# A change to a kernel

A Trainium2 kernel in raw Bass. Each change is traced through the code before it is run; then its result is given, and at the end why.

## The inputs

From the reference program:

~~~python
kernel_name = 'mk_gnn_preln_d1_gnn_r64_00b106'
_drawn_inputs = setup_inputs
def setup_inputs(seed: int=0):
    np.random.seed(seed)
    _w = jnp.asarray
    def _rec_inputs():
        import jax
        import jax.numpy as jnp
        _gk = jax.random.key(seed)
        x = -0.0003713 + 1 * jax.random.normal(jax.random.fold_in(_gk, 1), (100000, 128), jnp.float32)
        src = jax.random.randint(jax.random.fold_in(_gk, 2), (25000,), 0, 100000, jnp.int32)
        dst = jnp.minimum((100000 * jax.random.uniform(jax.random.fold_in(_gk, 3), (25000,)) ** 2.0).astype(jnp.int32), 99999)
        _o = jnp.argsort(dst, stable=True)
        src = src[_o]
        dst = dst[_o]
        return (x, src, dst)
    x, src, dst = _rec_inputs()
    def _L0_gnn_setup():
        import jax, jax.numpy as jnp
        import numpy as np
        N = 100000
        E = 15625
        D_IN = 128
        D_OUT = 128
        key = jax.random.key(seed)
        ks = jax.random.split(key, 6)
        ego_embedding = jax.random.normal(ks[0], (N, D_IN), dtype=jnp.float32)
        norm = jax.random.uniform(ks[1], (N, 1), dtype=jnp.float32)
        src = jax.random.randint(ks[2], (E,), 0, N, dtype=jnp.int32)
        dst = jax.random.randint(ks[3], (E,), 0, N, dtype=jnp.int32)
        s = 1.0 / np.sqrt(D_IN)
        W1 = jax.random.uniform(ks[4], (D_IN, D_OUT), dtype=jnp.float32, minval=-s, maxval=s)
        W2 = jax.random.uniform(ks[5], (D_IN, D_OUT), dtype=jnp.float32, minval=-s, maxval=s)
        return {'ego_embedding': ego_embedding, 'norm': norm, 'src': src, 'dst': dst, 'W1': W1, 'W2': W2}
    _L0_gnn_all = _L0_gnn_setup()
    _L0_gnn_in = {k: v for k, v in _L0_gnn_all.items() if k in ('W1', 'W2')}
    del _L0_gnn_all
    return {'x': x, 'src': src, 'dst': dst, 'L0_gnn_W1': _L0_gnn_in['W1'], 'L0_gnn_W2': _L0_gnn_in['W2']}
def setup_inputs(seed=0):
    import zlib
    import numpy as np
    out = dict(_drawn_inputs(seed))
    spreads = {}
    factors = {'L0_gnn_W2': 3.703}
    for name, (base, spread) in spreads.items():
        noise = np.random.default_rng([zlib.crc32(name.encode()), seed]).standard_normal(out[name].shape)
        drawn = base * np.exp(spread * noise) if base else spread * noise
        out[name] = jnp.asarray(drawn.astype(out[name].dtype))
    for name, factor in factors.items():
        out[name] = (out[name] * factor).astype(out[name].dtype)
    return out
~~~

## The kernel

This version passes the check below. Parts that the changes do not touch are left out, as marked.

~~~python
from contextlib import ExitStack
import numpy as np
import concourse.bass as bass
from concourse import mybir
ALU = mybir.AluOpType
ACT = mybir.ActivationFunctionType
AX = mybir.AxisListType
F32 = mybir.dt.float32
F16 = mybir.dt.float16
BF16 = mybir.dt.bfloat16
I32 = mybir.dt.int32
P = 128
D = 128
EPS = 1e-5
NORM_MIN = 1e-12
SLOPE = 0.2
TD = 16
TE = 4
TS = TD + 2 * TE
NZ = 4
NQ = TD // 4
BUFS = 4
XBUFS = 12
UN = 12
class Step:
    def __init__(self, blk, r):
        self.blk, self.r = blk, r
    def __call__(self, d=0):
        return self.blk * UN + (self.r + d)
    def buf(self, d=0, n=BUFS):
        return (self.r + d) % n
    def dma(self, d=0, per=1, n=BUFS):
        return (self.blk * (UN // n) + ((self.r + d) // n + 1)) * (16 * per)
def gnn_preln_kernel(nc, x, src, dst, W1, W2, out):
    N = x.shape[0]
    E = src.shape[0]
    CH = P * TD
    STEPS = -(-N // CH)
    G = STEPS * TE
    assert G * P >= E and D == x.shape[1]
    LASTP = (N - (STEPS - 1) * CH) // TD
    assert (STEPS - 1) * CH + LASTP * TD == N
    Q = G // 2
    QW = 2 * P
    QF = E // QW
    QR = E - QF * QW
    assert QF == Q - 1 and 0 < QR < QW
    RW = G
    RL = E - (P - 1) * RW
    assert 0 < RL <= RW and 2 * RW + TE <= 512
    BEYOND = 1 << 17
    assert N < BEYOND
    PAD = float(1 << 20)
    AHEAD = 5
    LOOPS = (STEPS - 1 - AHEAD) // UN
    srcd = nc.dram_tensor("src_rows", [Q, QW], F32).ap()
    nfd = nc.dram_tensor("same_segment", [Q, QW], BF16).ap()
    GP = G * P
    CW = 4 * P
    padded = nc.dram_tensor("padded_edges", [2, GP], I32).ap()
    sdst = nc.dram_tensor("sorted_dst", [GP + 2, 1], I32).ap()
    ssrc = nc.dram_tensor("sorted_src", [GP + 2, 1], I32).ap()
    flagd = nc.dram_tensor("late_flag", [1, 1], I32).ap()
    lated = nc.dram_tensor("edge_rows", [Q * P, 2 * D], F32).ap()
    with ExitStack() as ctx:
        def sb(name, shape, dt=F32):
            return ctx.enter_context(nc.sbuf_tensor(name, shape, dt))
        def sem(name):
            return ctx.enter_context(nc.semaphore(name))
        def sems(name, n=BUFS):
            return [sem(f"{name}{i}") for i in range(n)]
        ident = sb("ident", [P, P])
# ... lines 73 to 77 left out
        xin = sb("xin", [P, BUFS, TD * D])
        ybuf = sb("ybuf", [P, BUFS, TD * D])
        xo = sb("xo", [P, 2, TD * D])
        ct = sb("ct", [P, 2, 4 * D])
        xs = sb("xs", [P, XBUFS, TE, D])
        xd = sb("xd", [P, XBUFS, TE, D])
        srow = sb("srow", [P, BUFS, TE * P])
        ge = sb("ge", [P, 2, 2, TE * P], F16)
        first = sb("first", [P, 1])
# ... lines 87 to 99 left out
        msg = sb("msg", [P, 2, TE * D])
        ye = sb("ye", [P, BUFS, TE * D])
        oe = sb("oe", [P, BUFS, TE, D])
# ... lines 103 to 107 left out
        bia = sb("bia", [P, 2, 2 * TE])
        ss = sb("ss", [P, BUFS, TD + TE])
        d2 = sb("d2", [P, TD + 3 * TE])
        dd = sb("dd", [P, TD + 3 * TE])
        rd = sb("rd", [P, 2, TD + 3 * TE])
        junk = sb("junk", [P, TD + TE, D], BF16)
        cjk = sb("cjk", [P, TE, RW], BF16)
        idx = sb("idx", [P, STEPS, 3, 2, 2], I32)
        idl = sb("idl", [P, Q, 2], I32)
        nd = sb("nd", [P, Q, 2])
        stage = sb("stage", [P, XBUFS, 2 * TE], I32)
        sstage = sb("sstage", [P, BUFS, TE], I32)
        lstage = sb("lstage", [P, 2, 2], I32)
        nf16 = sb("nf16", [Q, QW], BF16)
# ... lines 122 to 129 left out
        lrow = sb("lrow", [P, 2, 2 * D])
# ... lines 131 to 148 left out
        pt = ctx.enter_context(nc.psum_tensor("pt", [P, 2, 512], F32))
        pu = ctx.enter_context(nc.psum_tensor("pu", [P, 2, 512], F32))
        pe_s = ctx.enter_context(nc.psum_tensor("pe_s", [P, 512], F32))
        pe_d = ctx.enter_context(nc.psum_tensor("pe_d", [P, 512], F32))
        acc = ctx.enter_context(nc.psum_tensor("acc", [P, 512], F32))
        pe_x = ctx.enter_context(nc.psum_tensor("pe_x", [P, 512], F32))
        pe_m = pe_s
        sums = acc[:, 0:BUFS * (TD + TE)].rearrange("p (b t) -> p b t", b=BUFS)
# ... lines 157 to 181 left out
        s_flag = sem("s_flag")
# ... lines 183 to 208 left out
        out_stored = sems("out_stored")
# ... lines 210 to 222 left out
        msg_done = sem("msg_done")
        ye_done = sem("ye_done")
# ... lines 225 to 228 left out
        y_done = sem("y_done")
        sq_done = sem("sq_done")
        ss_done = sem("ss_done")
        d2_ready = sem("d2_ready")
        dd_ready = sem("dd_ready")
        rd_ready = sem("rd_ready")
        f_done = sem("f_done")
        z_done = sem("z_done")
        late_got = sems("late_got", 2)
        late_put = sem("late_put")
        lstaged = sem("lstaged")
        def steps(eng, do, last):
            for i in range(UN):
                do(Step(0, i), i)
            with eng.Fori(1, LOOPS) as blk:
                for r in range(UN):
                    do(Step(blk, r), None)
            for i in range(LOOPS * UN, last + 1):
                do(Step(LOOPS, i - LOOPS * UN), i)
        def has(i, d):
            return i is None or 0 <= i + d < STEPS
        def whole(n):
            return [(0, n // 16 * 16), (n // 16 * 16, n)] if n % 16 else [(0, n)]
        def chunk(t, s, i, d):
            if i is not None and i + d == STEPS - 1:
                return t[(STEPS - 1) * CH:N, :].rearrange("(p t) f -> p (t f)", t=TD), whole(LASTP)
            return t[bass.ds(s(d) * CH, CH), :].rearrange("(p t) f -> p (t f)", t=TD), whole(P)
        def more(i, d):
            return 16 * (len(whole(LASTP)) - 1) if i is not None and i + d == STEPS - 1 else 0
        block = ctx.enter_context(nc.Block())
        @block.sync
        def _(sp):
            sp.dma_start(w1[:], W1).then_inc(s_w, 16)
            sp.dma_start(w2[:], W2).then_inc(s_w, 16)
            sp.wait_ge(s_filled, 1)
            flat = lambda t, a, b, q: t[a:b].rearrange("(q w) -> q w", q=q)
            for row, shift in ((0, 0), (2, 1), (3, None)):
                rows_of = flat(src, 0, QF * QW, QF) if shift is None else flat(dst, shift, QF * QW + shift, QF)
                for lo, hi in whole(QF):
                    sp.dma_start(nat[lo:hi, row, :], rows_of[lo:hi]).then_inc(s_nat, 16)
            sp.dma_start(nat[1:QF, 1, :], flat(dst, QW - 1, QF * QW - 1, QF - 1)).then_inc(s_nat, 16)
            sp.dma_start(nat[0:1, 1, 1:QW], flat(dst, 0, QW - 1, 1)).then_inc(s_nat, 16)
# ... lines 271 to 274 left out
            for a, at in ((0, 0), (1, 1)):
                for lo, hi in ((0, 112), (112, P - 1)):
                    sp.dma_start(fdp[at + lo:at + hi, a, :], flat(dst, lo * RW, hi * RW, hi - lo)).then_inc(s_fd, 16)
            sp.dma_start(fdp[P - 1:P, 0, 0:RL], flat(dst, (P - 1) * RW, E, 1)).then_inc(s_fd, 16)
            sp.dma_start(fdp[0:1, 1, 0:RL], flat(dst, (P - 1) * RW, E, 1)).then_inc(s_fd, 16)
# ... lines 280 to 285 left out
            def load_srow(s, d):
                sp.dma_start(
                    srow[:, s.buf(d), :],
                    src_flat[bass.ds(s(d) * (TE * P), TE * P)].rearrange("(o w) -> o w", o=1).to_broadcast([P, TE * P]),
                ).then_inc(srow_loaded[s.buf(d)], 16)
            for i in range(3):
                load_srow(Step(0, 0), i)
            sp.wait_ge(s_late, 1)
            sp.dma_start(flagd, fli[:]).then_inc(s_flag, 16)
            def do(s, i):
                if has(i, 0):
                    if has(i, -4):
                        sp.wait_ge(f_done, s(-3))
                    src_rows, parts = chunk(x, s, i, 0)
                    for half, loaded in enumerate((x_loaded, x_loaded2)):
                        f = slice(half * TD * D // 2, (half + 1) * TD * D // 2)
                        for lo, hi in parts:
                            sp.dma_start(xin[lo:hi, s.buf(), f], src_rows[lo:hi, f]).then_inc(loaded[s.buf()], 16)
                    sp.dma_start(
                        same[:, s.buf(), :],
                        same_flat[bass.ds(s() * (TE * P), TE * P)].rearrange("(o w) -> o w", o=1).to_broadcast([P, TE * P]),
                    ).then_inc(same_loaded[s.buf()], 16)
                if has(i, 3):
                    if has(i, -1):
                        sp.wait_ge(ge_done, s())
                    load_srow(s, 3)
                if has(i, -4):
                    sp.wait_ge(f_done, s(-3))
                    dst_rows, parts = chunk(out, s, i, -4)
                    for lo, hi in parts:
                        sp.dma_start(dst_rows[lo:hi], xo[lo:hi, s.buf(-4, 2), :]).then_inc(out_stored[s.buf(-4)], 16)
                    sp.dma_start(lated[bass.ds(s(-4) * (2 * P), 2 * P), :].rearrange("(h p) w -> p h w", h=2),
                                 oe[:, s.buf(-4), :, :].rearrange("p (h t) f -> p h (t f)", h=2)
                                 ).then_inc(late_stored[s.buf(-4)], 16)
            steps(sp, do, STEPS + 3)
            for b in range(BUFS):
                n = len(range(b, STEPS, BUFS))
                sp.wait_ge(out_stored[b], 16 * n + (more(STEPS - 1, 0) if b == (STEPS - 1) % BUFS else 0))
                sp.wait_ge(late_stored[b], 16 * n)
        @block.gpsimd
        def _(pool):
            pool.memset(ident[:], 0.0).then_inc(s_zero, 1)
            pool.iota(iotai, pattern=[[1, QW]], base=0, channel_multiplier=0)
            pool.iota(rowi[:, 0:1], pattern=[[0, 1]], base=0, channel_multiplier=1).then_inc(s_iota, 1)
# ... lines 330 to 334 left out
            with pool.If(unsorted > 0):
                pool.wait_ge(u_begin, 1)
                for a, row in enumerate((0, 3)):
                    pool.dma_start(padded[a].rearrange("(q w) -> q w", q=Q), nat[:, row, :]).then_inc(u_pad, 16)
                pool.iota(cioi, pattern=[[1, CW]], base=0, channel_multiplier=0)
                pool.iota(place, pattern=[[0, 1]], base=0, channel_multiplier=1)
# ... lines 341 to 351 left out
                def load_chunk(c):
                    pool.dma_start(crowi, padded[0, bass.ds(c * CW, CW)].rearrange("(o w) -> o w", o=1)
                                   .to_broadcast([P, CW])).then_inc(u_row, 16)
# ... lines 355 to 360 left out
                def stage_group(g, b):
                    pool.tensor_copy(estage[:, b, :], ecol[:, bass.ds(g, 1), :].rearrange("p o c -> p (o c)")
                                     ).then_inc(u_staged, 1)
                def put_group(g, b, first=False, last=False):
                    if not first:
                        pool.wait_ge(u_put, g * 32)
                    pool.wait_ge(u_staged, g + 1)
                    if not last:
                        stage_group(g + 1, 1 - b)
                    for c, to in ((1, sdst), (2, ssrc)):
                        pool.indirect_dma_start(
                            out=to, out_offset=bass.IndirectOffsetOnAxis(ap=estage[:, b, 0:1], axis=0),
                            in_=estage[:, b, c:c + 1], in_offset=None, bounds_check=end_limit, oob_is_err=False,
                        ).then_inc(u_put, 16)
# ... lines 375 to 392 left out
            row_limit = pool.to_reg(N - 1)
            def gather(to, rows, index, limit, done):
                pool.indirect_dma_start(out=to, out_offset=None, in_=rows,
                                        in_offset=bass.IndirectOffsetOnAxis(ap=index, axis=0),
                                        bounds_check=limit, oob_is_err=False).then_inc(done, 16)
            def scatter(rows, index, done):
                pool.indirect_dma_start(out=out, out_offset=bass.IndirectOffsetOnAxis(ap=index, axis=0),
                                        in_=rows, in_offset=None,
                                        bounds_check=row_limit, oob_is_err=False).then_inc(done, 16)
            def stage_gather(s, d):
                pool.tensor_copy(stage[:, s.buf(d, XBUFS), :],
                                 idx[:, bass.ds(s(d), 1), 0:2, :, :].rearrange("p o a q h -> p (o a q h)")
                                 ).then_inc(staged, 1)
            def stage_scatter(s, d):
                pool.tensor_copy(sstage[:, s.buf(d), :],
                                 idx[:, bass.ds(s(d), 1), 2:3, :, :].rearrange("p o a q h -> p (o a q h)")
                                 ).then_inc(sstaged, 1)
            def gather_rows(s, i, d):
                b = s.buf(d, XBUFS)
                if has(i, d - XBUFS):
                    pool.wait_ge(relu_done, s(d - XBUFS + 1))
                    pool.wait_ge(f_done, s(d - XBUFS + 1))
                after = d - XBUFS + 1
                if has(i, after):
                    used = s.buf(after, XBUFS)
                    pool.wait_ge(xs_got[used], s.dma(after, TE, XBUFS))
                    pool.wait_ge(xd_got[used], s.dma(after, TE, XBUFS))
                pool.wait_ge(staged, s(d + 1))
                if has(i, d + 1):
# ... lines 422 to 430 left out
            def do(s, i):
                if has(i, AHEAD):
                    gather_rows(s, i, AHEAD)
                if has(i, -3):
                    b = s.buf(-3)
                    pool.wait_ge(f_done, s(-2))
                    pool.wait_ge(out_stored[b], s.dma(-3) + more(i, -3))
                    if has(i, -4):
                        pool.wait_ge(out_stored[s.buf(-4)], s.dma(-4))
                    if has(i, -6):
                        pool.wait_ge(scattered[s.buf(-6)], s.dma(-6, TE))
                    pool.wait_ge(sstaged, s(-2))
                    if has(i, -2):
                        stage_scatter(s, -2)
                    for k in range(TE):
                        scatter(oe[:, b, k, :], sstage[:, b, k:k + 1], scattered[b])
            steps(pool, do, STEPS + 2)
            for b in range(BUFS):
                n = len(range(b, STEPS, BUFS))
                pool.wait_ge(scattered[b], 16 * TE * n)
                pool.wait_ge(out_stored[b], 16 * n + (more(STEPS - 1, 0) if b == (STEPS - 1) % BUFS else 0))
                pool.wait_ge(late_stored[b], 16 * n)
            pool.wait_ge(s_flag, 16)
            late = pool.value_load(flagd, min_val=0, max_val=1)
            with pool.If(late > 0):
                def bring(q, b):
                    pool.tensor_copy(lstage[:, b, :], idl[:, bass.ds(q, 1), :].rearrange("p o h -> p (o h)")
                                     ).then_inc(lstaged, 1)
                    pool.dma_start(lrow[:, b, :], lated[bass.ds(q * P, P), :]).then_inc(late_got[b], 16)
                def put(q, b, times, first=False, last=False):
                    pool.wait_ge(late_got[b], times * 16 + 16)
                    if not first:
                        pool.wait_ge(late_put, q * 32)
                    pool.wait_ge(lstaged, q + 1)
                    if not last:
                        bring(q + 1, 1 - b)
                    for h in range(2):
                        scatter(lrow[:, b, h * D:(h + 1) * D], lstage[:, b, h:h + 1], late_put)
# ... lines 469 to 477 left out
        def _(dve):
            link = [0]
            def chain(ins):
                link[0] += 1
                ins.then_inc(s_ch, 1)
                dve.wait_ge(s_ch, link[0])
# ... lines 484 to 500 left out
            dve.tensor_scalar(nident[:], ident[:], -1.0, None, ALU.mult).then_inc(s_const, 1)
            dve.wait_ge(s_nat, 16 * (6 + 3 * len(whole(QF))))
            dve.scalar_tensor_tensor(flf, nat[:, 1, :], 0.0, nat[:, 0, :], ALU.add, ALU.is_gt, accum_out=ucol[:]
                                     ).then_inc(s_unsorted, 1)
# ... lines 505 to 534 left out
                def uchain(ins, after=0):
                    ulink[0] += 1
                    ins.then_inc(u_ch, 1)
                    dve.wait_ge(u_ch, ulink[0] + after)
# ... lines 539 to 604 left out
            dve.tensor_tensor_scan(rows[0:1, 8, Q - 1::-1], rows[0:1, 7, Q - 1::-1], rows[0:1, 6, Q - 1::-1], 0.0,
                                   ALU.mult, ALU.add).then_inc(s_totalrow, 1)
            dve.wait_ge(s_totals, 1)
            chain(dve.tensor_copy(flr[:], pe_d[0:Q, 0:1]))
# ... lines 609 to 621 left out
            dve.tensor_scalar(edge[:, 0:1], first[:], -1.0, 0.5, ALU.mult, ALU.add)
            dve.tensor_scalar(edge[:, 1:2], first[:], -1.0, -0.5, ALU.mult, ALU.add).then_inc(s_first, 1)
            chain(dve.tensor_scalar(cjk[:, 0, :], fdp[:, 1, :], first[:, 0:1], None, ALU.is_equal, ALU.add, accum_out=fcarf[:]))
            dve.tensor_scalar(fcar[:, 0:1], fcarf[:], 0.5, None, ALU.mult)
# ... lines 626 to 633 left out
            s4f = s4[:].rearrange("p q h -> p (q h)")
            def count_one(s, d, half, k):
                if k == 0:
                    dve.wait_ge(lk_done, s(d) * 2 + (half + 1))
                one = dve.tensor_scalar(cjk[:, half * 2 + k, :], pe_x[:, k * RW:(k + 1) * RW],
                                        s4f[:, bass.ds(s(d) * TE + (half * 2 + k), 1)], None,
                                        ALU.is_equal, ALU.add, accum_out=cnt[:, half * 2 + k:half * 2 + k + 1])
                if k == 1:
                    one.then_inc(cnt_done, 1)
            def degrees(s, d):
                dve.wait_ge(cnt_done, s(d) * 2 + 2)
                dve.scalar_tensor_tensor(deg[:], cnt[:], 1.0, pe_x[:, 2 * RW:2 * RW + TE], ALU.max, ALU.add
                                         ).then_inc(dg_chain, 1)
            def norms_of(s, d):
                dve.wait_ge(dg_chain, s(d + 1))
                dve.tensor_tensor(spread[:, s.buf(d, 2), 0:TE], deg[:], ndf[:, bass.ds(s(d) * TE, TE)], ALU.mult
                                  ).then_inc(dg_done, 1)
            def edge_spread(s, d):
                dve.wait_ge(dg_done, s(d + 1))
                dve.wait_ge(edge_bn_done, s(d + 1))
                dve.scalar_tensor_tensor(d2[:, TD + TE:TD + 3 * TE], m2[:, s.buf(d, 2), TD:TS], EPS * D,
                                         spread[:, s.buf(d, 2), :], ALU.add, ALU.mult).then_inc(d2_ready, 1)
            def edge_bias(s, d):
                dve.scalar_tensor_tensor(bia[:, s.buf(d, 2), :], mean[:, s.buf(d, 2), TD:TS], -1.0,
                                         rd[:, s.buf(d - 1, 2), TD + TE:TD + 3 * TE], ALU.mult, ALU.mult
                                         ).then_inc(affine_ready, 1)
# ... lines 660 to 669 left out
            def row_pair(s, d, at, rows):
                return dve.bn_stats(bst[:, s.buf(d, 2), at * 3:(at + 2) * 3], rows)
            def stats_dense(s, d, first, last, i=None):
                b = s.buf(d)
                if first == 0:
                    dve.wait_ge(x_loaded[b], s.dma(d) + more(i, d))
                for t in range(first, last, 2):
                    if t == TD // 2:
                        dve.wait_ge(x_loaded2[b], s.dma(d) + more(i, d))
                    pair = row_pair(s, d, t, xin[:, b, t * D:(t + 2) * D].rearrange("p (r f) -> p f r", r=2))
                if last == TD:
                    pair.then_inc(bn_done, 1)
            def stats_edges(s, d, k):
                e = s.buf(d, XBUFS)
                at = k % 2 * 2
                if k == 0:
                    dve.wait_ge(xs_got[e], s.dma(d, TE, XBUFS))
                if k == 2:
                    dve.wait_ge(xd_got[e], s.dma(d, TE, XBUFS))
                rows_in = (xs, xd)[k // 2]
                pair = row_pair(s, d, TD + 2 * k, rows_in[:, e, at:at + 2, :].rearrange("p r f -> p f r"))
                if k == 3:
                    pair.then_inc(edge_bn_done, 1)
            def stats_guard(s, d):
                dve.wait_ge(bn_done, s(d + 1))
                dve.tensor_scalar(guard[:, s.buf(d), 0:TD], m2[:, s.buf(d, 2), 0:TD], NORM_MIN * NORM_MIN / D,
                                  EPS * NORM_MIN * NORM_MIN, ALU.mult, ALU.add)
            def out_edges(s, first, last):
                b, e = s.buf(-2), s.buf(-2, XBUFS)
                for t in range(first, last):
                    dve.scalar_tensor_tensor(oe[:, b, t, :], ye[:, b, t * D:(t + 1) * D], rd[:, s.buf(0, 2), TD + t:TD + t + 1],
                                             xd[:, e, t, :], ALU.mult, ALU.add)
            def out_dense(s, first, last):
                b = s.buf(-2)
                for t in range(first, last):
                    f = slice(t * D, (t + 1) * D)
                    dve.scalar_tensor_tensor(xo[:, s.buf(-2, 2), f], ybuf[:, b, f], rd[:, s.buf(0, 2), t:t + 1],
                                                   xin[:, b, f], ALU.mult, ALU.add)
            def leaky_quarter(s, q):
                yq = ybuf[:, s.buf(-1), q * 512:(q + 1) * 512]
                done = dve.scalar_tensor_tensor(yq, yq, SLOPE, yq, ALU.mult, ALU.max)
                if q == 3:
                    done.then_inc(y_done, 1)
            stats_dense(Step(0, 0), 0, 0, TD, 0)
            for k in range(4):
                stats_edges(Step(0, 0), 0, k)
            edge_spread(Step(0, 0), 0)
            stats_guard(Step(0, 0), 0)
            dve.wait_ge(dd_ready, 1)
            dve.reciprocal(rd[:, 1, :], dd[:]).then_inc(rd_ready, 1)
            dve.wait_ge(rd_ready, 1)
            edge_bias(Step(0, 0), 0)
            def do(s, i):
                if has(i, -1):
                    b, h, hp = s.buf(-1), s.buf(-1, 2), s.buf(-2, 2)
                    dve.wait_ge(et_done, s())
                    dve.wait_ge(same_loaded[b], s.dma(-1))
                    if has(i, -3):
                        dve.wait_ge(em_done, s(-2))
# ... lines 729 to 753 left out
                if has(i, 1):
                    stats_edges(s, 1, 3)
                if has(i, -1):
                    leaky_quarter(s, 2)
                if has(i, -2):
                    dve.wait_ge(ss_done, s(-1))
                    norms = dve.tensor_tensor(d2[:, 0:TD + TE], ss[:, s.buf(-2), :], guard[:, s.buf(-2), :], ALU.max)
                    if not has(i, 1):
                        norms.then_inc(d2_ready, 1)
                if has(i, 1):
                    edge_spread(s, 1)
                if has(i, -1):
                    leaky_quarter(s, 3)
                if has(i, 1) and has(i, -1):
                    dve.wait_ge(t_done, s() * NQ)
                if has(i, 1):
                    stats_dense(s, 1, 0, 4, i)
                dve.wait_ge(dd_ready, s(2))
                if has(i, -1):
                    dve.wait_ge(relu_done, s())
                dve.reciprocal(rd[:, s.buf(0, 2), :], dd[:]).then_inc(rd_ready, 1)
                if has(i, 1):
                    stats_dense(s, 1, 4, 6, i)
# ... lines 777 to 779 left out
                if has(i, -2):
                    if has(i, -6):
                        dve.wait_ge(scattered[s.buf(-2)], s.dma(-6, TE))
                        dve.wait_ge(late_stored[s.buf(-2)], s.dma(-6))
                    if has(i, -4):
                        dve.wait_ge(out_stored[s.buf(-4)], s.dma(-4))
                if has(i, -2):
                    out_edges(s, 0, 2)
                if has(i, 1):
                    stats_dense(s, 1, 6, 8, i)
                if has(i, -2):
                    out_edges(s, 2, 4)
                if has(i, 1):
                    stats_dense(s, 1, 8, 10, i)
                if has(i, -2):
                    out_dense(s, 0, 2)
                if has(i, 1):
                    stats_dense(s, 1, 10, 12, i)
                if has(i, -2):
                    out_dense(s, 2, 4)
                if has(i, 1):
                    stats_dense(s, 1, 12, 14, i)
                if has(i, -2):
                    out_dense(s, 4, 6)
                if has(i, 1):
                    stats_dense(s, 1, 14, 16, i)
                if has(i, -2):
                    out_dense(s, 6, 8)
                if has(i, 1):
                    stats_guard(s, 1)
                if has(i, -2):
                    out_dense(s, 8, 9)
                if has(i, 2):
                    count_one(s, 2, 1, 0)
                if has(i, -2):
                    out_dense(s, 9, 10)
                if has(i, 2):
                    count_one(s, 2, 1, 1)
                if has(i, -2):
                    out_dense(s, 10, 11)
                if has(i, 2):
                    degrees(s, 2)
                if has(i, -2):
                    out_dense(s, 11, 12)
                if has(i, 2):
                    norms_of(s, 2)
                if has(i, -2):
                    b, f = s.buf(-2), slice((TD - NZ) * D, TD * D)
                    dve.wait_ge(z_done, s(-1))
                    dve.tensor_tensor(xo[:, s.buf(-2, 2), f], ybuf[:, b, f], xin[:, b, f], ALU.add).then_inc(f_done, 1)
                if has(i, -1):
                    mb = msg[:, s.buf(-1, 2), :]
                    dve.wait_ge(msg_done, s())
                    dve.scalar_tensor_tensor(ye[:, s.buf(-1), :], mb, SLOPE, mb, ALU.mult, ALU.max
                                             ).then_inc(ye_done, 1)
            steps(dve, do, STEPS + 1)
        @block.scalar
        def _(act):
            def row_signs(s, d, i=None):
                h = s.buf(d, 2)
                act.wait_ge(srow_loaded[s.buf(d)], s.dma(d))
                if i is None or i + d >= 2:
                    act.wait_ge(lk_done, s(d - 1) * 2)
                for sign in range(2):
                    last = act.activation(ge[:, h, sign, :], srow[:, s.buf(d), :], ACT.Sign, bias=edge[:, sign:sign + 1])
                last.then_inc(ge_done, 1)
# ... lines 846 to 850 left out
            def do(s, i):
                def relu_quarter(q):
                    act.wait_ge(t_done, s() * NQ + (q + 1))
                    if q >= 2 or has(i, -1):
                        act.wait_ge(m_done, s() * NQ + (q - 1))
                    act.activation(ct[:, q % 2, :], pt[:, q % 2, :], ACT.Relu).then_inc(t_evac, 1)
                def copy_quarter(q):
                    act.wait_ge(m_done, s() * NQ + (q + 1))
                    act.copy(ybuf[:, s.buf(), q * 512:(q + 1) * 512], pu[:, q % 2, :]).then_inc(u_evac, 1)
                def relu_rows(to, rows, scale, bias):
                    for t in range(TE):
                        last = act.activation(to[:, t, :], rows[:, t, :], ACT.Relu, bias=bias[:, t:t + 1],
                                              scale=scale[:, t:t + 1])
                    return last
                def squares(d, first, last):
                    b = s.buf(d)
                    for t in range(first, last):
                        act.activation(junk[:, t, :], ybuf[:, b, t * D:(t + 1) * D], ACT.Square,
                                       accum_out=sums[:, b, t:t + 1])
                if has(i, -1):
                    act.wait_ge(et_done, s())
                    if has(i, -3):
                        act.wait_ge(em_done, s(-2))
                        act.wait_ge(prod_done, s(-2))
                    act.copy(hdt[:, s.buf(-1, 2), :], pe_d[:]).then_inc(hdt_done, 1)
                if has(i, 0):
                    relu_quarter(0)
                if has(i, -2):
                    squares(-2, 10, 13)
                if has(i, 0):
                    relu_quarter(1)
                if has(i, -2):
                    squares(-2, 13, TD)
                if has(i, 0):
                    if has(i, -4):
                        act.wait_ge(f_done, s(-3))
                    copy_quarter(0)
                if has(i, 3):
                    row_signs(s, 3, i)
                if has(i, -2):
                    b = s.buf(-2)
                    act.wait_ge(ye_done, s(-1))
                    for t in range(TE):
                        last = act.activation(junk[:, TD + t, :], ye[:, b, t * D:(t + 1) * D], ACT.Square,
                                              accum_out=sums[:, b, TD + t:TD + t + 1])
                    last.then_inc(sq_done, 1)
                if has(i, 0):
                    relu_quarter(2)
                if has(i, -2):
                    act.wait_ge(sq_done, s(-1))
                    act.copy(ss[:, b, :], sums[:, b, :]).then_inc(ss_done, 1)
                if has(i, 0):
                    e, h, scs = s.buf(0, XBUFS), s.buf(0, 2), rd[:, s.buf(-1, 2), TD + TE:TD + 3 * TE]
                    act.wait_ge(affine_ready, s(1))
                    if has(i, -2):
                        act.wait_ge(et_done, s(-1))
                    relu_rows(hs[:, h], xs[:, e], scs[:, 0:TE], bia[:, h, 0:TE])
# ... lines 908 to 910 left out
                if has(i, 0):
                    copy_quarter(1)
                    relu_quarter(3)
                    relu_rows(hd[:, h], xd[:, e], scs[:, TE:2 * TE], bia[:, h, TE:2 * TE]).then_inc(relu_done, 1)
                if has(i, -1):
                    act.wait_ge(em_done, s())
                    if has(i, -3):
                        act.wait_ge(ye_done, s(-2))
                    act.copy(msg[:, s.buf(-1, 2), :], pe_m[:]).then_inc(msg_done, 1)
                if has(i, -2):
                    act.wait_ge(rd_ready, s(2))
                    for t in range(TD - NZ, TD):
                        row = ybuf[:, s.buf(-2), t * D:(t + 1) * D]
                        last = act.activation(row, row, ACT.Copy, scale=rd[:, s.buf(0, 2), t:t + 1])
                    last.then_inc(z_done, 1)
                if has(i, -1):
                    act.wait_ge(y_done, s())
                    squares(-1, 0, 3)
                if has(i, 0):
                    copy_quarter(2)
                if has(i, -1):
                    squares(-1, 3, 5)
                if has(i, 0):
                    copy_quarter(3)
                if has(i, -1):
                    squares(-1, 5, 10)
            steps(act, do, STEPS + 1)
        @block.tensor
        def _(pe):
            pe.wait_ge(s_const, 1)
            pe.wait_ge(s_unsorted, 1)
            pe.matmul(pe_x[0:1, 0:Q], ucol[:, 0:1], ident[0:Q, 0:Q], start=True, stop=True).then_inc(s_urow, 1)
# ... lines 943 to 964 left out
            pe.wait_ge(s_w, 32)
            def lookup(s, d, half, i=None):
                h = s.buf(d, 2)
                if half == 0:
# ... lines 969 to 971 left out
                if half or i is None or i + d > 0:
                    pe.wait_ge(cnt_done, s(d) * 2 + half)
                for k in range(2):
                    edges = slice((half * 2 + k) * P, (half * 2 + k + 1) * P)
# ... lines 976 to 988 left out
                def turn_quarter(q):
                    if q >= 2 or has(i, -1):
                        pe.wait_ge(t_evac, s() * NQ + (q - 1))
                    for t in range(4):
                        f = slice(t * D, (t + 1) * D)
                        col = q * 4 + t
                        pe.matmul(pt[:, q % 2, f], xin[:, s.buf(), col * D:(col + 1) * D], ident[:],
                                  is_transpose=True, start=True, stop=False)
                        last = pe.matmul(pt[:, q % 2, f], mean[:, s.buf(0, 2), col:col + 1].to_broadcast([P, D]),
                                         nident[:], start=False, stop=True)
                    last.then_inc(t_done, 1)
                def mul_quarter(q):
                    pe.wait_ge(t_evac, s() * NQ + (q + 1))
                    if q >= 2 or has(i, -1):
                        pe.wait_ge(u_evac, s() * NQ + (q - 1))
                    for t in range(4):
                        f = slice(t * D, (t + 1) * D)
                        last = pe.matmul(pu[:, q % 2, f], ct[:, q % 2, f], w1[:], start=True, stop=True)
                    last.then_inc(m_done, 1)
# ... lines 1008 to 1044 left out
def kernel(**inputs):
# ... lines 1046 to 1049 left out
    for name in ("x", "src", "dst", "L0_gnn_W1", "L0_gnn_W2"):
        a = np.ascontiguousarray(inputs[name])
        arrays[f"in_{name}"] = a
        args.append(nc.dram_tensor(f"in_{name}", a.shape, mybir.dt.from_np(a.dtype), kind="ExternalInput").ap())
    out = nc.dram_tensor("out", arrays["in_x"].shape, F32, kind="ExternalOutput").ap()
# ... lines 1055 to 1058 left out
~~~

## The check

Each version is built for the chip and then run in the instruction-level simulator with its race detector on. The run must end, and the outputs must be finite and agree with the reference within bounds. A version can fail by a data race, a semaphore race, a deadlock, NaN or inf, wrong values, a read of memory that it has not written, or a refusal by the build. The simulator fills memory that was never written with NaN and refuses most reads of bytes that still belong to an earlier tile. The race detector takes semaphore waits and drains, with what follows from them, as order. Queue order serves between TensorE's matmuls and transposes, except in the row-tile case below; on another engine it does not order a compute instruction's write after an earlier compute instruction's read, whatever the distance. It also counts as data races, when nothing orders them, two engines on one PSUM bank and 32-partition quadrant, reads included; two matmuls from different row tiles of one tiling mode into one bank and quadrant; and two Pool instructions in which different Q7 cores both read or both write the same 16 partitions, the cores being counted from each operand's start partition. A wait on an engine's compute instruction covers its earlier compute instructions. Most reads of SBUF or PSUM bytes last written under another tensor's name are refused, padding included.

## Change 1, to the kernel above

~~~diff
--- before.py
+++ after.py
@@ -20,6 +20,7 @@
 NZ = 4
 NQ = TD // 4
 BUFS = 4
+HS = 6
 XBUFS = 12
 UN = 12
 class Step:
@@ -112,6 +113,7 @@
         rd = sb("rd", [P, 2, TD + 3 * TE])
         junk = sb("junk", [P, TD + TE, D], BF16)
         cjk = sb("cjk", [P, TE, RW], BF16)
+        junk2 = cjk[:].rearrange("p t w -> p (t w)")[:, 0:HS * D].rearrange("p (r f) -> p r f", r=HS)
         idx = sb("idx", [P, STEPS, 3, 2, 2], I32)
         idl = sb("idl", [P, Q, 2], I32)
         nd = sb("nd", [P, Q, 2])
@@ -234,6 +236,9 @@
         rd_ready = sem("rd_ready")
         f_done = sem("f_done")
         z_done = sem("z_done")
+        half_done = sem("half_done")
+        last_done = sem("last_done")
+        dsq_done = sem("dsq_done")
         late_got = sems("late_got", 2)
         late_put = sem("late_put")
         lstaged = sem("lstaged")
@@ -255,6 +260,8 @@
             return t[bass.ds(s(d) * CH, CH), :].rearrange("(p t) f -> p (t f)", t=TD), whole(P)
         def more(i, d):
             return 16 * (len(whole(LASTP)) - 1) if i is not None and i + d == STEPS - 1 else 0
+        def more_out(i, d):
+            return 16 * (2 * len(whole(LASTP)) - 1) if i is not None and i + d == STEPS - 1 else 0
         block = ctx.enter_context(nc.Block())
         @block.sync
         def _(sp):
@@ -309,18 +316,28 @@
                     if has(i, -1):
                         sp.wait_ge(ge_done, s())
                     load_srow(s, 3)
-                if has(i, -4):
+                if i == STEPS + 3:
+                    dst_rows, parts = chunk(out, s, i, -4)
+                    for half, done in enumerate((half_done, last_done)):
+                        f = slice(half * TD * D // 2, (half + 1) * TD * D // 2)
+                        sp.wait_ge(done, 1)
+                        for lo, hi in parts:
+                            sp.dma_start(dst_rows[lo:hi, f], xo[lo:hi, s.buf(-4, 2), f]
+                                         ).then_inc(out_stored[s.buf(-4)], 16)
+                    sp.wait_ge(f_done, s(-3))
+                elif has(i, -4):
                     sp.wait_ge(f_done, s(-3))
                     dst_rows, parts = chunk(out, s, i, -4)
                     for lo, hi in parts:
                         sp.dma_start(dst_rows[lo:hi], xo[lo:hi, s.buf(-4, 2), :]).then_inc(out_stored[s.buf(-4)], 16)
+                if has(i, -4):
                     sp.dma_start(lated[bass.ds(s(-4) * (2 * P), 2 * P), :].rearrange("(h p) w -> p h w", h=2),
                                  oe[:, s.buf(-4), :, :].rearrange("p (h t) f -> p h (t f)", h=2)
                                  ).then_inc(late_stored[s.buf(-4)], 16)
             steps(sp, do, STEPS + 3)
             for b in range(BUFS):
                 n = len(range(b, STEPS, BUFS))
-                sp.wait_ge(out_stored[b], 16 * n + (more(STEPS - 1, 0) if b == (STEPS - 1) % BUFS else 0))
+                sp.wait_ge(out_stored[b], 16 * n + (more_out(STEPS - 1, 0) if b == (STEPS - 1) % BUFS else 0))
                 sp.wait_ge(late_stored[b], 16 * n)
         @block.gpsimd
         def _(pool):
@@ -434,7 +451,7 @@
                 if has(i, -3):
                     b = s.buf(-3)
                     pool.wait_ge(f_done, s(-2))
-                    pool.wait_ge(out_stored[b], s.dma(-3) + more(i, -3))
+                    pool.wait_ge(out_stored[b], s.dma(-3) + more_out(i, -3))
                     if has(i, -4):
                         pool.wait_ge(out_stored[s.buf(-4)], s.dma(-4))
                     if has(i, -6):
@@ -445,13 +462,13 @@
                     for k in range(TE):
                         scatter(oe[:, b, k, :], sstage[:, b, k:k + 1], scattered[b])
             steps(pool, do, STEPS + 2)
+            pool.wait_ge(s_flag, 16)
+            late = pool.value_load(flagd, min_val=0, max_val=1)
             for b in range(BUFS):
                 n = len(range(b, STEPS, BUFS))
                 pool.wait_ge(scattered[b], 16 * TE * n)
-                pool.wait_ge(out_stored[b], 16 * n + (more(STEPS - 1, 0) if b == (STEPS - 1) % BUFS else 0))
+                pool.wait_ge(out_stored[b], 16 * n + (more_out(STEPS - 1, 0) if b == (STEPS - 1) % BUFS else 0))
                 pool.wait_ge(late_stored[b], 16 * n)
-            pool.wait_ge(s_flag, 16)
-            late = pool.value_load(flagd, min_val=0, max_val=1)
             with pool.If(late > 0):
                 def bring(q, b):
                     pool.tensor_copy(lstage[:, b, :], idl[:, bass.ds(q, 1), :].rearrange("p o h -> p (o h)")
@@ -694,22 +711,34 @@
                 dve.wait_ge(bn_done, s(d + 1))
                 dve.tensor_scalar(guard[:, s.buf(d), 0:TD], m2[:, s.buf(d, 2), 0:TD], NORM_MIN * NORM_MIN / D,
                                   EPS * NORM_MIN * NORM_MIN, ALU.mult, ALU.add)
-            def out_edges(s, first, last):
+            def out_edges(s, first, last, done=None):
                 b, e = s.buf(-2), s.buf(-2, XBUFS)
                 for t in range(first, last):
-                    dve.scalar_tensor_tensor(oe[:, b, t, :], ye[:, b, t * D:(t + 1) * D], rd[:, s.buf(0, 2), TD + t:TD + t + 1],
-                                             xd[:, e, t, :], ALU.mult, ALU.add)
-            def out_dense(s, first, last):
+                    row = dve.scalar_tensor_tensor(oe[:, b, t, :], ye[:, b, t * D:(t + 1) * D],
+                                                   rd[:, s.buf(0, 2), TD + t:TD + t + 1],
+                                                   xd[:, e, t, :], ALU.mult, ALU.add)
+                if done is not None:
+                    row.then_inc(done, 1)
+            def out_dense(s, first, last, done=None):
                 b = s.buf(-2)
                 for t in range(first, last):
                     f = slice(t * D, (t + 1) * D)
-                    dve.scalar_tensor_tensor(xo[:, s.buf(-2, 2), f], ybuf[:, b, f], rd[:, s.buf(0, 2), t:t + 1],
+                    row = dve.scalar_tensor_tensor(xo[:, s.buf(-2, 2), f], ybuf[:, b, f], rd[:, s.buf(0, 2), t:t + 1],
                                                    xin[:, b, f], ALU.mult, ALU.add)
+                if done is not None:
+                    row.then_inc(done, 1)
             def leaky_quarter(s, q):
                 yq = ybuf[:, s.buf(-1), q * 512:(q + 1) * 512]
                 done = dve.scalar_tensor_tensor(yq, yq, SLOPE, yq, ALU.mult, ALU.max)
                 if q == 3:
                     done.then_inc(y_done, 1)
+            def last_squares(s, first, last):
+                b = s.buf(-1)
+                for t in range(first, last):
+                    row = ybuf[:, b, t * D:(t + 1) * D]
+                    one = dve.scalar_tensor_tensor(junk2[:, t, :], row, 1.0, row, ALU.mult, ALU.mult,
+                                                   accum_out=ss[:, b, t:t + 1])
+                return one
             stats_dense(Step(0, 0), 0, 0, TD, 0)
             for k in range(4):
                 stats_edges(Step(0, 0), 0, k)
@@ -757,6 +786,8 @@
                     leaky_quarter(s, 2)
                 if has(i, -2):
                     dve.wait_ge(ss_done, s(-1))
+                    if i is not None and i >= STEPS:
+                        dve.wait_ge(dsq_done, i - STEPS + 1)
                     norms = dve.tensor_tensor(d2[:, 0:TD + TE], ss[:, s.buf(-2), :], guard[:, s.buf(-2), :], ALU.max)
                     if not has(i, 1):
                         norms.then_inc(d2_ready, 1)
@@ -764,6 +795,11 @@
                     edge_spread(s, 1)
                 if has(i, -1):
                     leaky_quarter(s, 3)
+                if i is not None and i >= STEPS - 1 and has(i, -1):
+                    dve.wait_ge(y_done, s())
+                    if i >= STEPS:
+                        dve.wait_ge(dsq_done, i - STEPS + 1)
+                    last_squares(s, 0, HS).then_inc(dsq_done, 1)
                 if has(i, 1) and has(i, -1):
                     dve.wait_ge(t_done, s() * NQ)
                 if has(i, 1):
@@ -783,51 +819,71 @@
                         dve.wait_ge(late_stored[s.buf(-2)], s.dma(-6))
                     if has(i, -4):
                         dve.wait_ge(out_stored[s.buf(-4)], s.dma(-4))
-                if has(i, -2):
-                    out_edges(s, 0, 2)
-                if has(i, 1):
-                    stats_dense(s, 1, 6, 8, i)
-                if has(i, -2):
-                    out_edges(s, 2, 4)
-                if has(i, 1):
-                    stats_dense(s, 1, 8, 10, i)
-                if has(i, -2):
-                    out_dense(s, 0, 2)
-                if has(i, 1):
-                    stats_dense(s, 1, 10, 12, i)
-                if has(i, -2):
-                    out_dense(s, 2, 4)
-                if has(i, 1):
-                    stats_dense(s, 1, 12, 14, i)
-                if has(i, -2):
-                    out_dense(s, 4, 6)
-                if has(i, 1):
-                    stats_dense(s, 1, 14, 16, i)
-                if has(i, -2):
-                    out_dense(s, 6, 8)
-                if has(i, 1):
-                    stats_guard(s, 1)
-                if has(i, -2):
-                    out_dense(s, 8, 9)
-                if has(i, 2):
-                    count_one(s, 2, 1, 0)
-                if has(i, -2):
-                    out_dense(s, 9, 10)
-                if has(i, 2):
-                    count_one(s, 2, 1, 1)
-                if has(i, -2):
-                    out_dense(s, 10, 11)
-                if has(i, 2):
-                    degrees(s, 2)
-                if has(i, -2):
-                    out_dense(s, 11, 12)
-                if has(i, 2):
-                    norms_of(s, 2)
-                if has(i, -2):
-                    b, f = s.buf(-2), slice((TD - NZ) * D, TD * D)
-                    dve.wait_ge(z_done, s(-1))
-                    dve.tensor_tensor(xo[:, s.buf(-2, 2), f], ybuf[:, b, f], xin[:, b, f], ALU.add).then_inc(f_done, 1)
-                if has(i, -1):
+                if i == STEPS + 1:
+                    b, half = s.buf(-2), TD // 2
+                    out_dense(s, 0, half, half_done)
+                    dve.wait_ge(z_done, STEPS - 2)
+                    for q in range(2):
+                        f = slice((half + q * 4) * D, (half + (q + 1) * 4) * D)
+                        last = dve.tensor_tensor(xo[:, s.buf(-2, 2), f], ybuf[:, b, f], xin[:, b, f], ALU.add)
+                    last.then_inc(last_done, 1)
+                    out_edges(s, 0, TE, f_done)
+                elif i == STEPS:
+                    out_dense(s, 0, 4)
+                    dve.wait_ge(msg_done, s())
+                    dve.scalar_tensor_tensor(ye[:, s.buf(-1), :], msg[:, s.buf(-1, 2), :], SLOPE, msg[:, s.buf(-1, 2), :],
+                                             ALU.mult, ALU.max).then_inc(ye_done, 1)
+                    out_edges(s, 0, TE)
+                    out_dense(s, 4, TD, f_done)
+                elif i == STEPS - 1:
+                    out_edges(s, 0, TE)
+                    out_dense(s, 0, TD, f_done)
+                else:
+                    if has(i, -2):
+                        out_edges(s, 0, 2)
+                    if has(i, 1):
+                        stats_dense(s, 1, 6, 8, i)
+                    if has(i, -2):
+                        out_edges(s, 2, 4)
+                    if has(i, 1):
+                        stats_dense(s, 1, 8, 10, i)
+                    if has(i, -2):
+                        out_dense(s, 0, 2)
+                    if has(i, 1):
+                        stats_dense(s, 1, 10, 12, i)
+                    if has(i, -2):
+                        out_dense(s, 2, 4)
+                    if has(i, 1):
+                        stats_dense(s, 1, 12, 14, i)
+                    if has(i, -2):
+                        out_dense(s, 4, 6)
+                    if has(i, 1):
+                        stats_dense(s, 1, 14, 16, i)
+                    if has(i, -2):
+                        out_dense(s, 6, 8)
+                    if has(i, 1):
+                        stats_guard(s, 1)
+                    if has(i, -2):
+                        out_dense(s, 8, 9)
+                    if has(i, 2):
+                        count_one(s, 2, 1, 0)
+                    if has(i, -2):
+                        out_dense(s, 9, 10)
+                    if has(i, 2):
+                        count_one(s, 2, 1, 1)
+                    if has(i, -2):
+                        out_dense(s, 10, 11)
+                    if has(i, 2):
+                        degrees(s, 2)
+                    if has(i, -2):
+                        out_dense(s, 11, 12)
+                    if has(i, 2):
+                        norms_of(s, 2)
+                    if has(i, -2):
+                        b, f = s.buf(-2), slice((TD - NZ) * D, TD * D)
+                        dve.wait_ge(z_done, s(-1))
+                        dve.tensor_tensor(xo[:, s.buf(-2, 2), f], ybuf[:, b, f], xin[:, b, f], ALU.add).then_inc(f_done, 1)
+                if has(i, -1) and i != STEPS:
                     mb = msg[:, s.buf(-1, 2), :]
                     dve.wait_ge(msg_done, s())
                     dve.scalar_tensor_tensor(ye[:, s.buf(-1), :], mb, SLOPE, mb, ALU.mult, ALU.max
@@ -875,11 +931,11 @@
                     act.copy(hdt[:, s.buf(-1, 2), :], pe_d[:]).then_inc(hdt_done, 1)
                 if has(i, 0):
                     relu_quarter(0)
-                if has(i, -2):
+                if has(i, -2) and i != STEPS + 1:
                     squares(-2, 10, 13)
                 if has(i, 0):
                     relu_quarter(1)
-                if has(i, -2):
+                if has(i, -2) and i != STEPS + 1:
                     squares(-2, 13, TD)
                 if has(i, 0):
                     if has(i, -4):
@@ -898,7 +954,8 @@
                     relu_quarter(2)
                 if has(i, -2):
                     act.wait_ge(sq_done, s(-1))
-                    act.copy(ss[:, b, :], sums[:, b, :]).then_inc(ss_done, 1)
+                    of = HS if i is not None and i >= STEPS else 0
+                    act.copy(ss[:, b, of:TD + TE], sums[:, b, of:TD + TE]).then_inc(ss_done, 1)
                 if has(i, 0):
                     e, h, scs = s.buf(0, XBUFS), s.buf(0, 2), rd[:, s.buf(-1, 2), TD + TE:TD + 3 * TE]
                     act.wait_ge(affine_ready, s(1))
@@ -917,23 +974,27 @@
                     if has(i, -3):
                         act.wait_ge(ye_done, s(-2))
                     act.copy(msg[:, s.buf(-1, 2), :], pe_m[:]).then_inc(msg_done, 1)
-                if has(i, -2):
+                if i is not None and i in (STEPS - 1, STEPS):
+                    pass
+                elif has(i, -2):
                     act.wait_ge(rd_ready, s(2))
-                    for t in range(TD - NZ, TD):
+                    for t in range(TD // 2 if i == STEPS + 1 else TD - NZ, TD):
                         row = ybuf[:, s.buf(-2), t * D:(t + 1) * D]
                         last = act.activation(row, row, ACT.Copy, scale=rd[:, s.buf(0, 2), t:t + 1])
                     last.then_inc(z_done, 1)
+                late = i is not None and i >= STEPS - 1
                 if has(i, -1):
                     act.wait_ge(y_done, s())
-                    squares(-1, 0, 3)
+                    if not late:
+                        squares(-1, 0, 3)
                 if has(i, 0):
                     copy_quarter(2)
-                if has(i, -1):
+                if has(i, -1) and not late:
                     squares(-1, 3, 5)
                 if has(i, 0):
                     copy_quarter(3)
                 if has(i, -1):
-                    squares(-1, 5, 10)
+                    squares(-1, HS if late else 5, TD if i == STEPS else 10)
             steps(act, do, STEPS + 1)
         @block.tensor
         def _(pe):
~~~

### Trace

1. The diff in order.
- `HS = 6`. `junk2` is a view of `cjk`.
- New semaphores `half_done`, `last_done`, `dsq_done`, and `more_out`.
- sync: the last dense store becomes two column halves on `out_stored`; totals use `more_out`.
- Pool: `more_out` in two waits; the flag read moves ahead of the final waits.
- Vector: `done` arguments; `last_squares` writes `junk2` and `ss`; new waits before `norms`; special tails for i = STEPS-1, STEPS, STEPS+1; the `ye` write moves at i = STEPS.
- Scalar: fewer `squares`, a partial `ss` copy, the row scaling dropped at two steps and widened at the last.

2. Numbers. CH = 2048 and N = 100000 give STEPS = 49, LASTP = 106, G = RW = 196, LOOPS = 3. `steps` unrolls i = 0..11 and i from 36 on, with i = None between. So i = 48, 49, 50 and 52 are all concrete, and `i == STEPS` is False for None. `whole(106)` is [(0,96),(96,106)], so `more` = 16 and `more_out` = 16*(4-1) = 48.

3. `junk2` size and name. `cjk` holds 4*196 = 784 bf16 per partition; HS*D = 768 fits, and the view belongs to `cjk` itself. Could it collide with the `cjk` writes of `count_one`? The last of those is for step 48, at i = 46, and `degrees` there runs `dve.wait_ge(cnt_done, s(d) * 2 + 2)`. That wait precedes i = 48. Between the two `last_squares` calls, `dve.wait_ge(dsq_done, i - STEPS + 1)` is 1 at i = 49. Closed.

4. Is `last_squares` legal, and does it see finished data? It is a vector op with two SBUF inputs of the same start partition, the form used by `leaky_quarter`; `accum_out` on `scalar_tensor_tensor` is already used for `ucol`. The Trainium skill warns that a same-engine read after write needs a semaphore; `dve.wait_ge(y_done, s())` asks for 48 at i = 48 and 49 at i = 49, exactly what `leaky_quarter(s, 3)` has raised by then.

5. Coverage of `ss`. i = 48 handles step 47 (slot 3) and i = 49 handles step 48 (slot 0), columns 0..5. Scalar for step 47: `squares(-1, 6, 10)` at i = 48, then 10..12 and 13..15 at i = 49. For step 48: `squares(-1, 6, 16)` at i = 49, and both `squares(-2, ...)` are skipped at i = 50. Copies at i = 49 and 50 take columns 6..19, so stale sums in 0..5 are not copied and the two engines write disjoint columns. Step 46 is copied whole at i = 48, after a full set of scalar squares. `norms` waits for `dsq_done` 1 at i = 49 and 2 at i = 50, which are the right calls. Slot 3 was last read at i = 45 and slot 0 at i = 46; the later `d2_ready`/`dd_ready` exchange covers those reads.

6. Dropping `act.wait_ge(rd_ready, s(2))` at i = 48 and 49: does it unprotect anything on Scalar? Sums slot 0, columns 10..15, are now written at i = 49; they were read by the copy at i = 46. That copy raises `ss_done`, Vector waits on it and later raises `rd_ready`, and Scalar waits on that at i = 46 and 47. Slot 3 was read at i = 45. `junk` rows 10..15 are written twice in i = 49, with `act.wait_ge(sq_done, s(-1))` between. Whichever unprinted line writes `dd` is partly hidden (908 to 910), but the removed wait stood after it; the exact `d2_ready` wait there is left out and unchanged. The printed dependents are covered.

7. Row scaling counts. `z_done` rises at i = 2..47, 46 times, and once at i = 50, giving 47. Vector waits for STEPS - 2 = 47 there. At i = 48 and 49 nothing is scaled by Scalar and `out_dense` covers rows 0..15 (4 then 12 at i = 49), so no row is scaled twice. At i = 50 Scalar scales 8..15 and Vector multiplies 0..7, then adds 8..11 and 12..15. `rd_ready` is 52 at i = 50, matching s(2).

8. Does the in-place scaling of rows 8..15 at i = 50 meet a reader? Vector's `last_squares` read rows 0..5. Scalar's own squares of rows 6..15 at i = 49 are covered by `sq_done` 49, waited in i = 50. Vector's `out_dense(s, 0, half, ...)` touches rows 0..7 only. Vector's wide reads start after `z_done`. Disjoint or ordered.

9. New `ybuf` reads at i = 48 and 49, rows 12..15: the writer is `leaky_quarter(3)` one iteration earlier. Scalar waited `y_done` in that iteration and then raised `ss_done`, which Vector waits on before the outputs. Reuse of `rd` by the reciprocal two iterations later follows `dd_ready`, which follows a later vector `d2_ready`, so the vector reads are covered. Lines 777 to 779, where the wait between reciprocal and its use would stand, are left out and unchanged.

10. Moved `ye` at i = 49. Can it deadlock? It waits for `msg_done` 49. Scalar's message copy needs `em_done` and `ye_done` 47, and before that `ye_done` 48, raised by Vector at i = 48. None needs the vector work after the move as far as printed (PE's side is partly left out). `i != STEPS` prevents a second write, so `ye_done` reaches 49 once, and Scalar at i = 50 asks for 49. `out_edges` at i = 49 reads slot 3, not the slot 0 just written.

11. Completion of the last outputs. `half_done` follows rows 0..7, `last_done` rows 8..15, and `f_done` (49th) the edges. A semaphore on a vector compute instruction covers the earlier compute ones.

12. `out_stored[0]` totals. Steps 0, 4, ..., 48 are 13 uses: 12*16 + 4*16 = 256. Pool at i = 51: s.dma(-3) = 13*16 = 208, plus 48 = 256. The closing waits use 16*13 + 48 = 256 on both engines. Could step 48's increments satisfy an earlier wait for 192? They are issued after `half_done`, which comes after Vector waited 192 at i = 48, so step 44 had landed. All four transfers are needed for 256, so no partial count is read as completion.

13. Other scatters against the split store: step 47's scatter still waits `f_done` 48 and its own stores. The new stores start after vector work of i = 50, the iteration in which `f_done` 49 was raised before, so no `scattered` wait has been lost.

14. Moved flag read. `pool.wait_ge(s_flag, 16)` still precedes `value_load(flagd, ...)`, and the block under `If` still follows all final waits. `flagd` is written once, early. Lines 469 to 477 are left out.

15. Weighing. No printed access loses its order and the counts match at the last trips. The riskiest new access is the pair of writers of `ss`, closed by disjoint columns and `dve.wait_ge(dsq_done, i - STEPS + 1)`. What risk remains lies in the unprinted scalar and PE lines. The forecast is a pass.

Verdict before the run: it passes the check (chance of passing: 87 in 100).

### Result

The version passed the check. It also gave the right result on a Trainium2 chip.

## Why change 1 passed

A near version was refused by the build:

~~~text
AssertionError: ran out of SBUF while allocating tensor lrow (dt.float32[128, 2, 256]); need 2048B, have 668B (base=228676, top=229344)
  line 1114, in kernel: gnn_preln_kernel(nc, *args, out)
  line 132, in gnn_preln_kernel: lrow = sb("lrow", [P, 2, 2 * D])
  line 68, in sb: return ctx.enter_context(nc.sbuf_tensor(name, shape, dt))
~~~

From that version to this one:

~~~diff
--- before.py
+++ after.py
@@ -21,5 +21,5 @@
 NQ = TD // 4
 BUFS = 4
-HS = 8
+HS = 6
 XBUFS = 12
 UN = 12
@@ -113,6 +113,6 @@
         rd = sb("rd", [P, 2, TD + 3 * TE])
         junk = sb("junk", [P, TD + TE, D], BF16)
-        junk2 = sb("junk2", [P, HS, D], BF16)
         cjk = sb("cjk", [P, TE, RW], BF16)
+        junk2 = cjk[:].rearrange("p t w -> p (t w)")[:, 0:HS * D].rearrange("p (r f) -> p r f", r=HS)
         idx = sb("idx", [P, STEPS, 3, 2, 2], I32)
         idl = sb("idl", [P, Q, 2], I32)
@@ -798,4 +798,6 @@
                 if i is not None and i >= STEPS - 1 and has(i, -1):
                     dve.wait_ge(y_done, s())
+                    if i >= STEPS:
+                        dve.wait_ge(dsq_done, i - STEPS + 1)
                     last_squares(s, 0, HS).then_inc(dsq_done, 1)
                 if has(i, 1) and has(i, -1):
@@ -821,5 +823,5 @@
                     b, half = s.buf(-2), TD // 2
                     out_dense(s, 0, half, half_done)
-                    dve.wait_ge(z_done, s(-1))
+                    dve.wait_ge(z_done, STEPS - 2)
                     for q in range(2):
                         f = slice((half + q * 4) * D, (half + (q + 1) * 4) * D)
~~~

The change needs a scratch target for the squares, and `junk2` is a view of `cjk`, so it adds no SBUF. `cjk` holds TE*RW = 4*196 = 784 bf16 per partition, and HS*D = 6*128 = 768 fits; 8*128 = 1024 would not.

The near version declared `junk2` as its own tensor, 8*128*2 = 2048 B per partition. Its message reports `lrow` needing 2048 B with 668 B left. Six separate rows, 1536 B, would leave only 668 + 512 = 1180 B (not run). With no separate tensor, 2716 B would stand before `lrow`. The allocation rule comes from the message; the sizes come from the code.

Sharing creates overwrite hazards. The last `count_one`, at i = 46, is closed by `dve.wait_ge(cnt_done, s(d) * 2 + 2)`, 98 for step 48. The second `last_squares`, at i = 49, follows `dve.wait_ge(dsq_done, i - STEPS + 1)` = 1.

Another easy break is `dve.wait_ge(z_done, STEPS - 2)`. Scalar raises `z_done` at i = 2..47 and at i = 50, 46 + 1 = 47 times, so 47 is exact and a higher count would never arrive.

The trace in hindsight. The forecast was right. Step 3 decided it: 768 of 784 elements, `cnt_done` before reuse, `dsq_done` between the two calls. Step 7 closed the `z_done` count and step 12 the 256 on `out_stored`. Step 3 did not say that the sharing also avoids the space refusal which the near version met. Steps 6, 9 and 10 rested partly on left-out scalar, vector and PE lines; the simulator pass settles those doubts for the checker, and the chip run gave the right result.

To carry over. When a new scratch buffer is made a view of an existing tensor because SBUF is nearly full, check that its elements fit the host tensor and that a semaphore wait or an explicit drain orders the host's last use, and each earlier scratch write of the same bytes, before the next write.
